# Reordering of the two layer-norm statistics chains on the scalar and vector engines

A Trainium2 kernel in raw Bass, reviewed for correctness before it was run.

## The reference

~~~python
import numpy as np
import jax
import jax.numpy as jnp
def _softmax(x, axis=-1):
    return jax.nn.softmax(x, axis=axis)
def _gelu(x):
    return jax.nn.gelu(x, approximate=True)
def _silu(x):
    return jax.nn.silu(x)
def _sigmoid(x):
    return jax.nn.sigmoid(x)
def _layernorm(x, axis=-1, eps=1e-05):
    m = jnp.mean(x, axis=axis, keepdims=True)
    v = jnp.var(x, axis=axis, keepdims=True)
    return (x - m) / jnp.sqrt(v + eps)
def _scatter_add(tgt, idx, src, axis=0):
    return tgt.at[idx].add(src)
def _segment_sum(src, seg, n):
    return jax.ops.segment_sum(src, seg, n)
kernel_name = 'mk_seq_postln_d1_jaxref_r4_fa5f1f'
def setup_inputs(seed: int=0):
    np.random.seed(seed)
    _w = jnp.asarray
    def _L0_attn_setup():
        import jax, jax.numpy as jnp
        import numpy as np
        D_MODEL = 256
        N_HEADS = 16
        D_LATENT = 64
        HEAD_DIM = D_MODEL // N_HEADS
        def apply_rope(x):
            B, T, H, D = x.shape
            inv_freq = 1.0 / 10000.0 ** (jnp.arange(0, D, 2, dtype=jnp.float32) / D)
            t = jnp.arange(T, dtype=jnp.float32)
            freqs = t[:, None] * inv_freq[None, :]
            sin_f = jnp.sin(freqs)[None, :, None, :]
            cos_f = jnp.cos(freqs)[None, :, None, :]
            x1, x2 = jnp.split(x, 2, axis=-1)
            return jnp.concatenate([x1 * cos_f - x2 * sin_f, x1 * sin_f + x2 * cos_f], axis=-1)
        key = jax.random.key(seed)
        ks = jax.random.split(key, 10)
        B, T = (4, 1024)
        s = lambda fan_in: 1.0 / np.sqrt(fan_in)
        return {'x': jax.random.normal(ks[0], (B, T, D_MODEL), dtype=jnp.float32), 'Wq': jax.random.normal(ks[1], (D_MODEL, D_MODEL), dtype=jnp.float32) * s(D_MODEL), 'bq': jnp.zeros((D_MODEL,), jnp.float32), 'Wdown': jax.random.normal(ks[2], (D_MODEL, D_LATENT), dtype=jnp.float32) * s(D_MODEL), 'bdown': jnp.zeros((D_LATENT,), jnp.float32), 'Wup': jax.random.normal(ks[3], (D_LATENT, 2 * D_MODEL), dtype=jnp.float32) * s(D_LATENT), 'bup': jnp.zeros((2 * D_MODEL,), jnp.float32), 'Wout': jax.random.normal(ks[4], (D_MODEL, D_MODEL), dtype=jnp.float32) * s(D_MODEL), 'bout': jnp.zeros((D_MODEL,), jnp.float32)}
    _L0_attn_in = _L0_attn_setup()
    def _L0_ffn_setup():
        import jax, jax.numpy as jnp
        import numpy as np
        CAPACITY_FACTOR = 0.5
        key = jax.random.key(seed)
        ks = jax.random.split(key, 5)
        B, S, D, F = (4, 1024, 256, 1024)
        scale_in = 1.0 / np.sqrt(D)
        scale_ff = 1.0 / np.sqrt(F)
        return {'hidden_states': jax.random.normal(ks[0], (B, S, D), dtype=jnp.float32), 'w_router': jax.random.normal(ks[1], (D,), dtype=jnp.float32) * scale_in, 'W1': jax.random.normal(ks[2], (D, F), dtype=jnp.float32) * scale_in, 'b1': jnp.zeros((F,), dtype=jnp.float32), 'W2': jax.random.normal(ks[3], (F, D), dtype=jnp.float32) * scale_ff, 'b2': jnp.zeros((D,), dtype=jnp.float32)}
    _L0_ffn_in = _L0_ffn_setup()
    _d = {'L0_attn_x': _L0_attn_in['x'], 'L0_attn_Wq': _L0_attn_in['Wq'], 'L0_attn_bq': _L0_attn_in['bq'], 'L0_attn_Wdown': _L0_attn_in['Wdown'], 'L0_attn_bdown': _L0_attn_in['bdown'], 'L0_attn_Wup': _L0_attn_in['Wup'], 'L0_attn_bup': _L0_attn_in['bup'], 'L0_attn_Wout': _L0_attn_in['Wout'], 'L0_attn_bout': _L0_attn_in['bout'], 'L0_ffn_w_router': _L0_ffn_in['w_router'], 'L0_ffn_W1': _L0_ffn_in['W1'], 'L0_ffn_b1': _L0_ffn_in['b1'], 'L0_ffn_W2': _L0_ffn_in['W2'], 'L0_ffn_b2': _L0_ffn_in['b2']}
    _x0 = _d['L0_attn_x']
    _d['L0_attn_x'] = jax.random.normal(jax.random.fold_in(jax.random.key(seed), 1), (8, 1024, 256), dtype=_x0.dtype)
    del _x0
    return _d
def reference(L0_attn_x, L0_attn_Wq, L0_attn_bq, L0_attn_Wdown, L0_attn_bdown, L0_attn_Wup, L0_attn_bup, L0_attn_Wout, L0_attn_bout, L0_ffn_w_router, L0_ffn_W1, L0_ffn_b1, L0_ffn_W2, L0_ffn_b2):
    def _L0_attn_ref(x, Wq, bq, Wdown, bdown, Wup, bup, Wout, bout):
        import jax, jax.numpy as jnp
        import numpy as np
        D_MODEL = 256
        N_HEADS = 16
        D_LATENT = 64
        HEAD_DIM = D_MODEL // N_HEADS
        def apply_rope(x):
            B, T, H, D = x.shape
            inv_freq = 1.0 / 10000.0 ** (jnp.arange(0, D, 2, dtype=jnp.float32) / D)
            t = jnp.arange(T, dtype=jnp.float32)
            freqs = t[:, None] * inv_freq[None, :]
            sin_f = jnp.sin(freqs)[None, :, None, :]
            cos_f = jnp.cos(freqs)[None, :, None, :]
            x1, x2 = jnp.split(x, 2, axis=-1)
            return jnp.concatenate([x1 * cos_f - x2 * sin_f, x1 * sin_f + x2 * cos_f], axis=-1)
        B, T, D = x.shape
        H, Dh = (N_HEADS, HEAD_DIM)
        q = x @ Wq + bq
        kv_latent = x @ Wdown + bdown
        kv = kv_latent @ Wup + bup
        q = q.reshape(B, T, H, Dh)
        kv = kv.reshape(B, T, H, 2 * Dh)
        k, v = jnp.split(kv, 2, axis=-1)
        q = apply_rope(q)
        k = apply_rope(k)
        att = jnp.einsum('bthd,btgd->bthg', q, k) / jnp.sqrt(jnp.float32(Dh))
        att = jax.nn.softmax(att, axis=-1)
        out = jnp.einsum('bthg,btgd->bthd', att, v)
        out = out.reshape(B, T, D)
        return out @ Wout + bout
    def _L0_ffn_ref(hidden_states, w_router, W1, b1, W2, b2):
        import jax, jax.numpy as jnp
        import numpy as np
        CAPACITY_FACTOR = 0.5
        B, S, D = hidden_states.shape
        k = int(S * CAPACITY_FACTOR)
        scores = jnp.einsum('bsd,d->bs', hidden_states, w_router)
        top_scores, top_idx = jax.lax.top_k(scores, k)
        weights = jax.nn.sigmoid(top_scores)
        selected = jnp.take_along_axis(hidden_states, top_idx[:, :, None], axis=1)
        h = jax.nn.gelu(jnp.einsum('bkd,df->bkf', selected, W1) + b1)
        processed = jnp.einsum('bkf,fd->bkd', h, W2) + b2
        update = weights[:, :, None] * processed
        def scatter_one(xb, ib, ub):
            return xb.at[ib].add(ub)
        output = jax.vmap(scatter_one)(hidden_states, top_idx, update)
        return output
    x = L0_attn_x
    x = _layernorm(x + _L0_attn_ref(x, L0_attn_Wq, L0_attn_bq, L0_attn_Wdown, L0_attn_bdown, L0_attn_Wup, L0_attn_bup, L0_attn_Wout, L0_attn_bout), axis=-1)
    x = _layernorm(x + _L0_ffn_ref(x, L0_ffn_w_router, L0_ffn_W1, L0_ffn_b1, L0_ffn_W2, L0_ffn_b2), axis=-1)
    return x
_drawn_inputs = setup_inputs
def setup_inputs(seed=0):
    import zlib
    import numpy as np
    out = dict(_drawn_inputs(seed))
    spreads = {'L0_attn_bq': (0.0, 0.1),
     'L0_attn_bdown': (0.0, 0.1),
     'L0_attn_bup': (0.0, 0.1),
     'L0_attn_bout': (0.0, 0.1),
     'L0_ffn_b1': (0.0, 0.517),
     'L0_ffn_b2': (0.0, 0.354)}
    factors = {}
    for name, (base, spread) in spreads.items():
        noise = np.random.default_rng([zlib.crc32(name.encode()), seed]).standard_normal(out[name].shape)
        drawn = base * np.exp(spread * noise) if base else spread * noise
        out[name] = jnp.asarray(drawn.astype(out[name].dtype))
    for name, factor in factors.items():
        out[name] = (out[name] * factor).astype(out[name].dtype)
    return out
~~~

## The kernel before

This version passed the check below.

Parts that the change does not touch are left out, as marked.

~~~python
from contextlib import ExitStack
import concourse.bass as bass
from concourse import mybir
F32 = mybir.dt.float32
BF16 = mybir.dt.bfloat16
U32 = mybir.dt.uint32
ALU = mybir.AluOpType
ACT = mybir.ActivationFunctionType
AX = mybir.AxisListType
P = 128
EPS = 1e-5
def build_layer(nc, xT, x, Wq, Wdown, bdown, Wup, Wout, biases, w_router, W1, b1, W2, out,
                x1_dram, score_dram, chosen_dram, proc_dram):
    N, D = out.shape
    H, DH = 16, D // 16
    L = Wdown.shape[1]
    F = W1.shape[1]
    S = 1024
    B = N // S
    TB = S // P
    K = S // 2
    SB_ = K // P
    KD = D // P
    FT = F // P
    PAIRS = H * H * DH
    ZROW = B * K
    TILES = B * TB
    QH_POOL = (8, 8, 10, 10, 12, 12, 12, 10)
    PG_POOL = (8, 8, 10, 10, 13, 12, 11, 10)
    SCALE = float(DH) ** -0.5
    with ExitStack() as ctx:
        def sb(name, shape, dt=F32):
            return ctx.enter_context(nc.sbuf_tensor(name, shape, dt))
        def ps(name):
            return ctx.enter_context(nc.psum_tensor(name, [P, 512], F32))
        def sem(name):
            return ctx.enter_context(nc.semaphore(name))
# ... lines 38 to 56 left out
        xT_sb = sb("xT_sb", [P, 4, KD, P])
        x_sb = sb("x_sb", [P, 4, D])
        latT_sb = sb("latT_sb", [L + 1, P])
        q_sb = sb("q_sb", [P, 2, D])
# ... lines 61 to 69 left out
        oT_sb = sb("oT_sb", [P, KD, P])
        resid = sb("resid", [P, D])
        total = sb("total", [P, 1])
        neg_mean = sb("neg_mean", [P, 1])
        square_junk = sb("square_junk", [P, D])
        square_sum = sb("square_sum", [P, 1])
        var_eps = sb("var_eps", [P, 1])
# ... lines 77 to 100 left out
        upd_gated = sb("upd_gated", [P, D])
        z_sb = sb("z_sb", [P, 2, D])
        z_total = sb("z_total", [P, 1])
        z_neg_mean = sb("z_neg_mean", [P, 2])
        z_square_sum = sb("z_square_sum", [P, 1])
        z_var_eps = sb("z_var_eps", [P, 2])
        z_rstd = sb("z_rstd", [P, 2])
        out_sb = sb("out_sb", [P, 2, D])
        psQ, psKV, psO0, psO1, psW, psF0, psF1, psR = [ps(n) for n in
            ("psQ", "psKV", "psO0", "psO1", "psW", "psF0", "psF1", "psR")]
        psO = [psO0, psO1]
        psF = [psF0, psF1]
        proj_loaded, rest_loaded, parts_loaded = sem("proj_loaded"), sem("rest_loaded"), sem("parts_loaded")
        xT_loaded = [sem(f"xT_loaded{i}") for i in range(4)]
        x_loaded = [sem(f"x_loaded{i}") for i in range(4)]
        x1_stored = [sem(f"x1_stored{i}") for i in range(4)]
        score_stored, row_loaded, batch_loaded = sem("score_stored"), sem("row_loaded"), sem("batch_loaded")
# ... lines 118 to 131 left out
        pv_pool, pv_dve, oT_made, oT_copied = sem("pv_pool"), sem("pv_dve"), sem("oT_made"), sem("oT_copied")
        attn_made, resid_ready, mean_ready = sem("attn_made"), sem("resid_ready"), sem("mean_ready")
        square_ready, var_ready, rstd_ready = sem("square_ready"), sem("var_ready"), sem("rstd_ready")
        x1_ready, score_ready = sem("x1_ready"), sem("score_ready")
        gated_ready, z_ready, zmean_ready = sem("gated_ready"), sem("z_ready"), sem("zmean_ready")
        zsquare_ready, zvar_ready, zrstd_ready = sem("zsquare_ready"), sem("zvar_ready"), sem("zrstd_ready")
        out_ready = sem("out_ready")
        score_kept, compared, ranked = sem("score_kept"), sem("compared"), sem("ranked")
        rank_added = sem("rank_added")
# ... lines 141 to 152 left out
        N_PROJ, N_REST = 5, 6
        N_ZERO = 1 + 2 * B * K // S
        QK, SM, PV, OUT, NORM = 1, 2, 3, 4, 5
        LAST = 3 * TB + 2
        FIRST = 4
# ... lines 158 to 181 left out
        def _(sp):
# ... lines 183 to 206 left out
            def step(b, t):
                T = b * TB + t
                if has(T, 0):
                    load_xT(T + 2, t + 2)
                if has(T, OUT - 1):
                    i = T - OUT + 1
                    c = (t - OUT + 1) % 4
                    wait_alone(sp, resid_ready, i - 3)
                    sp.dma_start(x_sb[:, c, :], x[bass.ds(i * P, P), :]).then_inc(x_loaded[c], 16)
                if has(T, LAST):
                    f = T - LAST
                    wait_alone(sp, z_ready, f - 1)
                    sp.dma_start(x1_back[:, t % 2, :], x1_dram[bass.ds(f * P, P), :]
                                 ).then_inc(x1_back_loaded[t % 2], 16)
                if has(T, LAST + 3):
                    f = T - LAST - 3
                    u = (t - 5) % 2
                    wait_alone(sp, out_ready, f + 1)
                    sp.dma_start(out[bass.ds(f * P, P), :], out_sb[:, u, :]).then_inc(out_stored[u], 16)
                if has(T, NORM):
                    i = T - NORM
                    c = (t - NORM) % 4
                    wait_alone(sp, x1_ready, i + 1)
                    sp.dma_start(x1_dram[bass.ds(i * P, P), :], x1_sb[:, c, :]).then_inc(x1_stored[c], 16)
                if batch(b, 1) and t == 4:
# ... lines 232 to 272 left out
        def _(pe):
            def bias_rows(acc, n):
                pe.matmul(acc[:, 0:D], ones_parts[:], bias_parts[:, n * D:(n + 1) * D], start=True, stop=False)
            def step(b, t):
                T = b * TB + t
                if has(T, 0):
# ... lines 279 to 292 left out
                    mm.then_inc(q_made, 1)
                if isinstance(T, int) and T == OUT:
                    pe.wait_ge(rest_loaded, 16 * N_REST)
                if has(T, OUT):
                    i = T - OUT
                    wait(pe, oT_copied, i + 1)
                    wait(pe, resid_ready, i)
                    bias_rows(psW, 1)
                    for a in range(KD):
                        mm = pe.matmul(psW[:, 0:D], oT_sb[:, a, :], wout_sb[:, a, :],
                                       start=False, stop=(a == KD - 1))
                    mm.then_inc(attn_made, 1)
                if has(T, 0):
                    wait(pe, lat_copied, T + 1)
                    pe.matmul(psKV[:], latT_sb[:], wup_sb[:], start=True, stop=True).then_inc(kv_made, 1)
                if batch(b, 2) and t == 2:
                    wait(pe, chosen_loaded, 16 * (b - 1))
                    wait(pe, proc_ready, (b - 2) * SB_)
                    for a in range(KD):
                        for s in range(SB_):
                            mm = pe.transpose(psF[a][:, s * P:(s + 1) * P], chosen_x[:, s, a * P:(a + 1) * P], ident[:])
                        mm.then_inc(chosenT_made, 1)
                if batch(b, 2):
                    for f in hidden_tiles(t):
                        n = (b - 2) * FT + f
                        wait(pe, hid_ready, n - 1)
                        if f < 2:
                            wait(pe, chosenT_copied, KD * (b - 1))
                        for a in range(KD):
                            mm = pe.matmul(psF[f % 2][:], w1_sb[:, a, f * P:(f + 1) * P], chosenT[:, a, :],
                                           start=(a == 0), stop=(a == KD - 1))
                        mm.then_inc(hid_made, 1)
                lag, slots = slot_tiles(t)
                if batch(b, lag):
                    for s in slots:
                        n = (b - lag) * SB_ + s
                        wait(pe, hid_ready, (b - lag + 1) * FT)
                        wait(pe, proc_ready, n - 1)
                        bias_rows(psF[s % 2], 2)
                        for f in range(FT):
                            mm = pe.matmul(psF[s % 2][:, 0:D], hidT[:, f, s * P:(s + 1) * P], w2_sb[:, f, :],
                                           start=False, stop=(f == FT - 1))
                        mm.then_inc(proc_made, 1)
                if has(T, PV):
                    i = T - PV
                    u = (t - PV) % 2
                    wait(pe, oT_copied, i)
                    for g in range(H):
                        if g == 0:
                            wait(pe, pv_pool, i + 1)
                        if g == PG_POOL[t]:
                            wait(pe, pv_dve, i + 1)
                        for a in range(KD):
                            mm = pe.matmul(psO[a][:, 0:P], pv_prod[:, u, g * D + a * P:g * D + (a + 1) * P], ident[:],
                                           start=(g == 0), stop=(g == H - 1), is_transpose=True)
                    mm.then_inc(oT_made, 1)
                if batch(b, 1) and compared_tiles(t):
                    for j in compared_tiles(t):
                        wait(pe, compared, TB * (b - 1) + j + 1)
                        if j == 0:
                            wait(pe, ranked, b - 1)
                        for n in range(TB):
                            mm = pe.matmul(psR[:, n:n + 1], beats[:, j % 2, n * P:(n + 1) * P], ones_col[:],
                                           start=(j == 0 and n == 0), stop=False, skip_group_check=True)
                        mm = pe.matmul(psR[:, j:j + 1], ties[:, j % 2, :], ones_col[:],
                                       start=False, stop=(j == TB - 1), skip_group_check=True)
                        mm.then_inc(rank_added, 1)
            pe.wait_ge(proj_loaded, 16 * N_PROJ)
            pe.wait_ge(consts_ready, 1)
            pe.wait_ge(dve_consts, 1)
            program(pe, step)
        @block.scalar
        def _(act):
            def step(b, t):
                T = b * TB + t
                if has(T, 0):
                    wait(act, lat_made, T + 1)
                    wait(act, kv_made, T)
                    nc.scalar.activation(latT_sb[0:L, :], psKV[0:L, 0:P], ACT.Identity, bias=bdown_sb[:]
                                         ).then_inc(lat_copied, 1)
                    wait(act, q_made, T + 1)
                    wait(act, qk_dve, T - 1)
                    wait(act, qk_pool, T - 1)
                    nc.scalar.activation(q_sb[:, t % 2, :], psQ[:, 0:D], ACT.Copy, scale=SCALE).then_inc(q_copied, 1)
                    wait(act, kv_made, T + 1)
                    wait(act, pv_dve, T - 3)
                    wait(act, pv_pool, T - 3)
                    nc.scalar.activation(kv_sb[:, t % 4, :], psKV[:], ACT.Copy).then_inc(kv_copied, 1)
                if has(T, LAST + 1):
                    f = T - LAST - 1
                    u = (t - 3) % 2
                    wait(act, upd_gathered[u], 16 * ((b - 3) * (TB // 2) + (t - 3) // 2 + 1))
                    if t == 3:
                        wait(act, last_gate, b - 2)
                    wait(act, z_ready, f)
                    n = (t - 3) % TB
                    nc.scalar.activation(upd_gated[:], upd[:, u, :], ACT.Copy, scale=gate[2][:, n:n + 1]
                                         ).then_inc(gated_ready, 1)
                if has(T, OUT):
                    i = T - OUT
                    wait(act, resid_ready, i + 1)
                    wait(act, x1_ready, i)
                    nc.scalar.activation(neg_mean[:], total[:], ACT.Copy, scale=-1.0 / D).then_inc(mean_ready, 1)
                    wait(act, mean_ready, i + 1)
                    wait(act, var_ready, i)
                    nc.scalar.activation(square_junk[:], resid[:], ACT.Square, bias=neg_mean[:],
                                         accum_out=square_sum[:]).then_inc(square_ready, 1)
                if has(T, LAST + 1):
                    wait(act, z_ready, f + 1)
                    wait(act, out_ready, f - 1)
                    nc.scalar.activation(z_neg_mean[:, u:u + 1], z_total[:], ACT.Copy, scale=-1.0 / D
                                         ).then_inc(zmean_ready, 1)
                    wait(act, zmean_ready, f + 1)
                    wait(act, zvar_ready, f)
                    if has(T, OUT):
                        wait(act, square_ready, i + 1)
                    nc.scalar.activation(square_junk[:], z_sb[:, u, :], ACT.Square, bias=z_neg_mean[:, u:u + 1],
                                         accum_out=z_square_sum[:]).then_inc(zsquare_ready, 1)
                if batch(b, 1) and t == 5:
                    wait(act, score_kept, b)
                    wait(act, gate_summed, b - 1)
                    nc.scalar.activation(gate_exp[:], score_old[:], ACT.Exp, scale=-1.0).then_inc(gate_exped, 1)
                if has(T, SM):
                    i = T - SM
                    wait(act, max_ready, i + 1)
                    wait(act, probs_ready, i)
                    for h in range(H):
                        e = nc.scalar.activation(expo[:, h * H:(h + 1) * H], logits[:, h * H:(h + 1) * H], ACT.Exp,
                                                 bias=neg_max[:, h:h + 1], accum_out=row_sum[:, h:h + 1])
                    e.then_inc(exp_ready, 1)
                if batch(b, 2):
                    if t == 2:
                        for a in range(KD):
                            wait(act, chosenT_made, KD * (b - 2) + a + 1)
                            wait(act, hid_made, (b - 2) * FT)
                            nc.scalar.activation(chosenT[:, a, :], psF[a][:], ACT.Copy).then_inc(chosenT_copied, 1)
                    for f in hidden_tiles(t):
                        wait(act, hid_made, (b - 2) * FT + f + 1)
                        wait(act, proc_made, (b - 2) * SB_)
                        nc.scalar.activation(hidT[:, f, :], psF[f % 2][:], ACT.Gelu_apprx_tanh,
                                             bias=b1_sb[:, f:f + 1]).then_inc(hid_ready, 1)
                lag, slots = slot_tiles(t)
                if batch(b, lag):
                    for s in slots:
                        wait(act, proc_made, (b - lag) * SB_ + s + 1)
                        wait(act, proc_stored[s % 2], 16 * ((b - lag) * (SB_ // 2) + s // 2))
                        nc.scalar.activation(proc_sb[:, s % 2, :], psF[s % 2][:, 0:D], ACT.Copy).then_inc(proc_ready, 1)
                if has(T, PV):
                    i = T - PV
                    wait(act, oT_made, i + 1)
                    wait(act, attn_made, i)
                    for a in range(KD):
                        o = nc.scalar.activation(oT_sb[:, a, :], psO[a][:, 0:P], ACT.Copy)
                    o.then_inc(oT_copied, 1)
            act.wait_ge(proj_loaded, 16 * N_PROJ)
            program(act, step)
        def heads(ap, h0, h1):
            return ap.rearrange("p (h d) -> p h d", h=H)[:, h0:h1, :].unsqueeze(2).broadcast_to([P, h1 - h0, H, DH])
        def qk_products(eng, t, h0, h1):
            u = t % 2
            keys = kv_sb[:, t % 4, :].rearrange("p (g e) -> p g e", g=H)[:, :, 0:DH]
            return eng.tensor_tensor(
                qk_prod[:, u, h0 * H * DH:h1 * H * DH].rearrange("p (h g d) -> p h g d", h=h1 - h0, g=H),
                heads(q_sb[:, u, :], h0, h1), keys.unsqueeze(1).broadcast_to([P, h1 - h0, H, DH]), ALU.mult)
        def pv_products(eng, t, g0, g1):
            u = t % 2
            weight = probs[:, u, :].rearrange("p (h g) -> p g h", h=H)[:, g0:g1, :]
            values = kv_sb[:, t % 4, :].rearrange("p (g e) -> p g e", g=H)[:, g0:g1, DH:2 * DH]
            return eng.tensor_tensor(
                pv_prod[:, u, g0 * H * DH:g1 * H * DH].rearrange("p (g h d) -> p g h d", g=g1 - g0, h=H),
                weight.unsqueeze(3).broadcast_to([P, g1 - g0, H, DH]),
                values.unsqueeze(2).broadcast_to([P, g1 - g0, H, DH]), ALU.mult)
        @block.gpsimd
        def _(pool):
            pool.memset(ident[:], 0.0).then_inc(pool_cleared, 1)
            pool.memset(after[:], 1.0).then_inc(pool_cleared, 1)
            pool.wait_ge(pool_cleared, 2)
            pool.affine_select(out=ident[:], in_=ident[:], compare_op=ALU.not_equal, fill=1.0, base=0,
                               pattern=[[-1, P]], channel_multiplier=1).then_inc(pool_cleared, 1)
            pool.affine_select(out=after[:], in_=after[:], compare_op=ALU.is_gt, fill=0.0, base=0,
                               pattern=[[1, P]], channel_multiplier=-1).then_inc(pool_cleared, 1)
            pool.wait_ge(pool_cleared, 4)
            pool.memset(minus_half[:], -0.5).then_inc(consts_ready, 1)
            pool.wait_ge(dve_consts, 1)
            pool.wait_ge(consts_ready, 1)
            def step(b, t):
                T = b * TB + t
                if has(T, PV):
                    i = T - PV
                    wait(pool, probs_ready, i + 1)
                    wait(pool, oT_made, i - 1)
                    pv_products(pool, t - PV, 0, PG_POOL[t]).then_inc(pv_pool, 1)
                if has(T, LAST):
                    f = T - LAST
                    if t == 2:
                        for c in range(2):
                            wait(pool, proc_stored[c], (b - 2) * (16 * SB_ // 2))
                        wait(pool, zero_stored, 16 * N_ZERO)
                        wait(pool, last_route, b - 2)
                    wait_alone(pool, gated_ready, f - 1)
                    n = (t - 2) % TB
                    pool.indirect_dma_start(upd[:, n % 2, :], None, proc_dram,
                                            bass.IndirectOffsetOnAxis(route[2][:, n:n + 1], 0)
                                            ).then_inc(upd_gathered[n % 2], 16)
                if has(T, QK):
                    i = T - QK
                    wait(pool, q_copied, i + 1)
                    wait(pool, kv_copied, i + 1)
                    wait(pool, logits_ready, 2 * (i - 1))
                    qk_products(pool, t - QK, 0, QH_POOL[t]).then_inc(qk_pool, 1)
                if has(T, OUT):
                    i = T - OUT
                    wait(pool, var_ready, i + 1)
                    wait(pool, x1_ready, i)
                    pool.tensor_tensor(rstd[:], var_eps[:], minus_half[:], ALU.pow).then_inc(rstd_ready, 1)
                if has(T, LAST + 2):
                    f = T - LAST - 2
                    c = (t - 4) % 2
                    wait(pool, zvar_ready, f + 1)
                    wait(pool, out_ready, f - 1)
                    pool.tensor_tensor(z_rstd[:, c:c + 1], z_var_eps[:, c:c + 1], minus_half[:], ALU.pow
                                       ).then_inc(zrstd_ready, 1)
                lag, scattered = scattered_tiles(t)
                if batch(b, lag) and scattered:
                    if t == 7:
                        wait(pool, routed, b)
                        wait(pool, batch_loaded, 16 * b)
                        wait_alone(pool, chosen_loaded, 16 * (b - 1))
                    for n in scattered:
                        pool.indirect_dma_start(chosen_dram, bass.IndirectOffsetOnAxis(rank_u[:, n:n + 1], 0),
                                                x1_batch[:, n, :], None, bounds_check=K - 1, oob_is_err=False
                                                ).then_inc(chosen_scattered, 16)
            program(pool, step)
        @block.vector
        def _(dve):
            dve.memset(latT_sb[L:L + 1, :], 1.0)
            dve.memset(ones_parts[:], 1.0)
            dve.memset(ones_col[:], 1.0)
            dve.memset(slot_base[:], float(-ZROW))
            dve.memset(zero_rows[:], 0.0).then_inc(dve_consts, 1)
            dve.wait_ge(proj_loaded, 16 * N_PROJ)
            dve.tensor_copy(bias_cut[:, 0, :], bias_sb[:]).then_inc(bias_step, 1)
            dve.wait_ge(bias_step, 1)
            dve.tensor_tensor(bias_rest[:], bias_sb[:], bias_cut[:, 0, :], ALU.subtract).then_inc(bias_step, 1)
            dve.wait_ge(bias_step, 2)
            dve.tensor_copy(bias_cut[:, 1, :], bias_rest[:]).then_inc(bias_step, 1)
            dve.wait_ge(bias_step, 3)
            dve.tensor_tensor(bias_rest[:], bias_rest[:], bias_cut[:, 1, :], ALU.subtract).then_inc(bias_step, 1)
            dve.wait_ge(bias_step, 4)
            dve.tensor_copy(bias_cut[:, 2, :], bias_rest[:]).then_inc(bias_step, 1)
            dve.wait_ge(consts_ready, 1)
            def reduce_logits(u, h0, h1):
                return dve.tensor_reduce(
                    logits[:, h0 * H:h1 * H],
                    qk_prod[:, u, h0 * H * DH:h1 * H * DH].rearrange("p (n d) -> p n d", d=DH), AX.X, ALU.add)
            def step(b, t):
                T = b * TB + t
                if batch(b, 3) and t == 2:
                    for c in range(2):
                        wait(dve, upd_gathered[c], (b - 3) * (16 * TB // 2))
                    wait(dve, kept_route, b - 2)
                    dve.tensor_copy(route[2][:], route[1][:]).then_inc(last_route, 1)
                if has(T, NORM):
                    i = T - NORM
                    c = (t - NORM) % 4
                    if isinstance(T, int) and T == NORM:
                        dve.wait_ge(rest_loaded, 16 * N_REST)
                    wait(dve, rstd_ready, i + 1)
                    wait(dve, x1_stored[c], 16 * (2 * b + (t - NORM) // 4))
                    dve.tensor_scalar(x1_sb[:, c, :], resid[:], neg_mean[:], rstd[:],
                                      ALU.add, ALU.mult).then_inc(x1_ready, 1)
                if has(T, LAST + 3):
                    f = T - LAST - 3
                    u = (t - 5) % 2
                    wait(dve, zrstd_ready, f + 1)
                    wait(dve, out_stored[u], 16 * ((b - 3) * (TB // 2) + (t - 5) // 2))
                    dve.tensor_scalar(out_sb[:, u, :], z_sb[:, u, :], z_neg_mean[:, u:u + 1],
                                      z_rstd[:, u:u + 1], ALU.add, ALU.mult).then_inc(out_ready, 1)
                if has(T, NORM):
                    wait(dve, x1_ready, i + 1)
                    wait(dve, score_ready, i)
                    if t == NORM:
                        wait(dve, score_kept, b)
                    n = (t - NORM) % TB
                    dve.tensor_tensor_reduce(out=score_junk[:], in0=x1_sb[:, c, :], in1=router_sb[:], scale=1.0,
                                             scalar=0.0, op0=ALU.mult, op1=ALU.add,
                                             accum_out=score_new[:, n:n + 1]).then_inc(score_ready, 1)
                if batch(b, 1) and t == 4:
                    wait(dve, score_ready, TB * b)
                    wait(dve, score_stored, 16 * (b - 1))
                    wait(dve, gate_exped, b - 1)
                    wait(dve, compared, TB * (b - 1))
                    dve.tensor_copy(score_old[:], score_new[:]).then_inc(score_kept, 1)
                if has(T, OUT):
                    i = T - OUT
                    c = (t - OUT) % 4
                    wait(dve, attn_made, i + 1)
                    wait(dve, x_loaded[c], 16 * (2 * b + (t - OUT) // 4 + 1))
                    wait(dve, x1_ready, i)
                    wait(dve, mean_ready, i)
                    dve.scalar_tensor_tensor(out=resid[:], in0=psW[:, 0:D], scalar=1.0, in1=x_sb[:, c, :],
                                             op0=ALU.mult, op1=ALU.add, accum_out=total[:]).then_inc(resid_ready, 1)
                if has(T, LAST + 1):
                    f = T - LAST - 1
                    u = (t - 3) % 2
                    wait(dve, gated_ready, f + 1)
                    wait(dve, x1_back_loaded[u], 16 * ((b - 3) * (TB // 2) + (t - 3) // 2 + 1))
                    wait(dve, out_ready, f - 1)
                    wait(dve, zmean_ready, f)
                    dve.scalar_tensor_tensor(out=z_sb[:, u, :], in0=x1_back[:, u, :], scalar=2.0, in1=upd_gated[:],
                                             op0=ALU.mult, op1=ALU.add, accum_out=z_total[:]).then_inc(z_ready, 1)
                if has(T, SM):
                    i = T - SM
                    wait(dve, exp_ready, i)
                    wait(dve, qk_dve, i + 1)
                    reduce_logits((t - SM) % 2, QH_POOL[t - 1], H).then_inc(logits_ready, 1)
                    wait(dve, qk_pool, i + 1)
                    reduce_logits((t - SM) % 2, 0, QH_POOL[t - 1]).then_inc(logits_ready, 1)
                if has(T, SM):
                    wait(dve, logits_ready, 2 * (T - SM + 1))
                    dve.tensor_reduce(neg_max[:], logits[:].rearrange("p (h g) -> p h g", h=H), AX.X, ALU.max,
                                      negate=True).then_inc(max_ready, 1)
                if has(T, PV):
                    i = T - PV
                    wait(dve, probs_ready, i + 1)
                    wait(dve, oT_made, i - 1)
                    pv_products(dve, t - PV, PG_POOL[t], H).then_inc(pv_dve, 1)
                if has(T, QK):
                    i = T - QK
                    wait(dve, q_copied, i + 1)
                    wait(dve, kv_copied, i + 1)
                    wait(dve, logits_ready, 2 * (i - 1))
                    qk_products(dve, t - QK, QH_POOL[t], H).then_inc(qk_dve, 1)
                if batch(b, 1) and compared_tiles(t):
                    if t == 4:
                        wait(dve, row_loaded, 16 * b)
                    for j in compared_tiles(t):
                        own = score_old[:, j:j + 1]
                        wait(dve, rank_added, TB * (b - 1) + j - 1)
                        dve.tensor_scalar(beats[:, j % 2, 0:(j + 1) * P], score_row[:, 0:(j + 1) * P], own, None,
                                          ALU.is_lt)
                        if j < TB - 1:
                            dve.tensor_scalar(beats[:, j % 2, (j + 1) * P:S], score_row[:, (j + 1) * P:S], own, None,
                                              ALU.is_le)
                        dve.scalar_tensor_tensor(out=ties[:, j % 2, :], in0=score_row[:, j * P:(j + 1) * P], scalar=own,
                                                 in1=after[:], op0=ALU.is_equal, op1=ALU.mult).then_inc(compared, 1)
                if batch(b, 2) and t == 7:
                    wait(dve, last_route, b - 2)
                    wait(dve, last_gate, b - 2)
                    dve.tensor_copy(gate[1][:], gate[0][:])
                    dve.tensor_copy(route[1][:], route[0][:]).then_inc(kept_route, 1)
                if batch(b, 1) and t == 7:
                    r = 3 * (b - 1)
                    wait(dve, rank_added, TB * b)
                    wait(dve, chosen_scattered, 16 * TB * (b - 1))
                    dve.tensor_copy(rank_f[:], psR[:, 0:TB]).then_inc(ranked, 1)
                    wait(dve, gate_exped, b)
                    dve.tensor_scalar(gate_sum[:], gate_exp[:], 1.0, None, ALU.add).then_inc(gate_summed, 1)
                    wait(dve, ranked, b)
                    dve.tensor_scalar(chosen[:], rank_f[:], float(K), None, ALU.is_lt)
                    dve.tensor_scalar(route_f[:], rank_f[:], slot_base[:], None, ALU.add).then_inc(rank_step, 1)
                    dve.tensor_copy(rank_u[:], rank_f[:])
                    dve.tensor_scalar(slot_base[:], slot_base[:], float(K), None, ALU.add)
                    wait(dve, rank_step, r + 1)
                    dve.tensor_tensor(route_f[:], route_f[:], chosen[:], ALU.mult).then_inc(rank_step, 1)
                    wait(dve, gate_summed, b)
                    wait(dve, kept_route, b - 1)
                    dve.reciprocal(gate[0][:], gate_sum[:])
                    wait(dve, rank_step, r + 2)
                    dve.tensor_scalar(route[0][:], route_f[:], float(ZROW), None, ALU.add).then_inc(rank_step, 1)
                    wait(dve, rank_step, r + 3)
                    dve.tensor_copy(rank_f[:], route_f[:]).then_inc(routed, 1)
                if has(T, SM):
                    i = T - SM
                    wait(dve, exp_ready, i + 1)
                    dve.reciprocal(row_inv[:], row_sum[:]).then_inc(inv_ready, 1)
                if has(T, OUT):
                    wait(dve, square_ready, T - OUT + 1)
                    dve.tensor_scalar(var_eps[:], square_sum[:], 1.0 / D, EPS, ALU.mult, ALU.add).then_inc(var_ready, 1)
                if has(T, LAST + 1):
                    wait(dve, zsquare_ready, f + 1)
                    wait(dve, zrstd_ready, f - 1)
                    dve.tensor_scalar(z_var_eps[:, u:u + 1], z_square_sum[:], 1.0 / D, EPS, ALU.mult, ALU.add
                                      ).then_inc(zvar_ready, 1)
                if has(T, SM):
                    wait(dve, inv_ready, i + 1)
                    wait(dve, pv_pool, i - 1)
                    wait(dve, pv_dve, i - 1)
                    dve.tensor_tensor(probs[:, (t - SM) % 2, :].rearrange("p (h g) -> p h g", h=H),
                                      expo[:].rearrange("p (h g) -> p h g", h=H),
                                      row_inv[:].unsqueeze(2).broadcast_to([P, H, H]), ALU.mult
                                      ).then_inc(probs_ready, 1)
                if batch(b, 3) and t == 2:
                    wait(dve, gated_ready, (b - 3) * TB)
                    dve.tensor_copy(gate[2][:], gate[1][:]).then_inc(last_gate, 1)
            program(dve, step)
_WEIGHTS = ["Wq", "Wdown", "bdown", "Wup", "Wout", "biases", "w_router", "W1", "b1", "W2"]
def kernel(L0_attn_x, L0_attn_Wq, L0_attn_bq, L0_attn_Wdown, L0_attn_bdown, L0_attn_Wup, L0_attn_bup, L0_attn_Wout,
           L0_attn_bout, L0_ffn_w_router, L0_ffn_W1, L0_ffn_b1, L0_ffn_W2, L0_ffn_b2):
    import numpy as np
    import concourse.bacc as bacc
    from concourse.bass_utils import run_bass_kernel_spmd
    Bn, Sn, Dn = L0_attn_x.shape
    x = np.asarray(L0_attn_x).reshape(Bn * Sn, Dn)
    xT = x.reshape(Bn * Sn // P, P, Dn // P, P).transpose(0, 3, 2, 1).reshape(Bn * Sn, Dn)
    pad = np.zeros((2 * P, Dn), x.dtype)
    arrays = {
        "xT": np.ascontiguousarray(np.concatenate([xT, pad])), "x": np.ascontiguousarray(np.concatenate([x, pad])),
        "Wq": L0_attn_Wq, "Wdown": L0_attn_Wdown,
# ... lines 702 to 709 left out
    ap = {k: nc.dram_tensor(k, v.shape, mybir.dt.from_np(v.dtype), kind="ExternalInput").ap()
          for k, v in arrays.items()}
    out = nc.dram_tensor("out", (Bn * Sn, Dn), F32, kind="ExternalOutput").ap()
    x1_dram = nc.dram_tensor("x1_dram", (Bn * Sn, Dn), F32, kind="Internal").ap()
    score_dram = nc.dram_tensor("score_dram", (1, Sn), F32, kind="Internal").ap()
    chosen_dram = nc.dram_tensor("chosen_dram", (Sn // 2, Dn), F32, kind="Internal").ap()
    proc_dram = nc.dram_tensor("proc_dram", (Bn * Sn // 2 + 1, Dn), F32, kind="Internal").ap()
# ... lines 717 to 720 left out
~~~

## The change

The change lets the second layer norm's statistics, for the tile with lag `LAST + 1`, run on the scalar engine ahead of the first norm's statistics for the tile with lag `OUT`. On the vector engine it moves the `resid` add behind the `z_sb` add and the two logit reductions, so that the vector engine does not sit waiting for the output projection while other work is ready. The scratch tile `square_junk` is still shared. Its two writers are ordered by `square_ready` and `zsquare_ready`, turned round to fit the new order.

~~~diff
--- before.py
+++ after.py
@@ -387,28 +387,29 @@
                     wait(act, z_ready, f)
                     n = (t - 3) % TB
                     nc.scalar.activation(upd_gated[:], upd[:, u, :], ACT.Copy, scale=gate[2][:, n:n + 1]
                                          ).then_inc(gated_ready, 1)
+                if has(T, LAST + 1):
+                    wait(act, z_ready, f + 1)
+                    wait(act, out_ready, f - 1)
+                    nc.scalar.activation(z_neg_mean[:, u:u + 1], z_total[:], ACT.Copy, scale=-1.0 / D
+                                         ).then_inc(zmean_ready, 1)
+                    wait(act, zmean_ready, f + 1)
+                    wait(act, zvar_ready, f)
+                    wait(act, square_ready, T - OUT)
+                    nc.scalar.activation(square_junk[:], z_sb[:, u, :], ACT.Square, bias=z_neg_mean[:, u:u + 1],
+                                         accum_out=z_square_sum[:]).then_inc(zsquare_ready, 1)
                 if has(T, OUT):
                     i = T - OUT
                     wait(act, resid_ready, i + 1)
                     wait(act, x1_ready, i)
                     nc.scalar.activation(neg_mean[:], total[:], ACT.Copy, scale=-1.0 / D).then_inc(mean_ready, 1)
                     wait(act, mean_ready, i + 1)
                     wait(act, var_ready, i)
+                    if has(T, LAST + 1):
+                        wait(act, zsquare_ready, f + 1)
                     nc.scalar.activation(square_junk[:], resid[:], ACT.Square, bias=neg_mean[:],
                                          accum_out=square_sum[:]).then_inc(square_ready, 1)
-                if has(T, LAST + 1):
-                    wait(act, z_ready, f + 1)
-                    wait(act, out_ready, f - 1)
-                    nc.scalar.activation(z_neg_mean[:, u:u + 1], z_total[:], ACT.Copy, scale=-1.0 / D
-                                         ).then_inc(zmean_ready, 1)
-                    wait(act, zmean_ready, f + 1)
-                    wait(act, zvar_ready, f)
-                    if has(T, OUT):
-                        wait(act, square_ready, i + 1)
-                    nc.scalar.activation(square_junk[:], z_sb[:, u, :], ACT.Square, bias=z_neg_mean[:, u:u + 1],
-                                         accum_out=z_square_sum[:]).then_inc(zsquare_ready, 1)
                 if batch(b, 1) and t == 5:
                     wait(act, score_kept, b)
                     wait(act, gate_summed, b - 1)
                     nc.scalar.activation(gate_exp[:], score_old[:], ACT.Exp, scale=-1.0).then_inc(gate_exped, 1)
@@ -582,17 +583,8 @@
                     wait(dve, score_stored, 16 * (b - 1))
                     wait(dve, gate_exped, b - 1)
                     wait(dve, compared, TB * (b - 1))
                     dve.tensor_copy(score_old[:], score_new[:]).then_inc(score_kept, 1)
-                if has(T, OUT):
-                    i = T - OUT
-                    c = (t - OUT) % 4
-                    wait(dve, attn_made, i + 1)
-                    wait(dve, x_loaded[c], 16 * (2 * b + (t - OUT) // 4 + 1))
-                    wait(dve, x1_ready, i)
-                    wait(dve, mean_ready, i)
-                    dve.scalar_tensor_tensor(out=resid[:], in0=psW[:, 0:D], scalar=1.0, in1=x_sb[:, c, :],
-                                             op0=ALU.mult, op1=ALU.add, accum_out=total[:]).then_inc(resid_ready, 1)
                 if has(T, LAST + 1):
                     f = T - LAST - 1
                     u = (t - 3) % 2
                     wait(dve, gated_ready, f + 1)
@@ -607,8 +599,17 @@
                     wait(dve, qk_dve, i + 1)
                     reduce_logits((t - SM) % 2, QH_POOL[t - 1], H).then_inc(logits_ready, 1)
                     wait(dve, qk_pool, i + 1)
                     reduce_logits((t - SM) % 2, 0, QH_POOL[t - 1]).then_inc(logits_ready, 1)
+                if has(T, OUT):
+                    i = T - OUT
+                    c = (t - OUT) % 4
+                    wait(dve, attn_made, i + 1)
+                    wait(dve, x_loaded[c], 16 * (2 * b + (t - OUT) // 4 + 1))
+                    wait(dve, x1_ready, i)
+                    wait(dve, mean_ready, i)
+                    dve.scalar_tensor_tensor(out=resid[:], in0=psW[:, 0:D], scalar=1.0, in1=x_sb[:, c, :],
+                                             op0=ALU.mult, op1=ALU.add, accum_out=total[:]).then_inc(resid_ready, 1)
                 if has(T, SM):
                     wait(dve, logits_ready, 2 * (T - SM + 1))
                     dve.tensor_reduce(neg_max[:], logits[:].rearrange("p (h g) -> p h g", h=H), AX.X, ALU.max,
                                       negate=True).then_inc(max_ready, 1)
~~~

## The check

The check is the build for the chip, then a run in the instruction-level simulator with its race detector on. The run must end, and the outputs must be finite and agree with the reference within bounds. The ways it can end:

A. it passes
B. a data race: two accesses to the same memory (SBUF, PSUM or DRAM) that nothing orders, a PSUM bank conflict among them
C. a semaphore race: a wait that different increments can meet, or an increment or clear that is not ordered with a wait and can change what the wait sees
D. deadlock or hang: instructions wait on each other for ever, whether the build finds the cycle, the simulator stops, or the run times out
E. NaN or inf turns up in an output or on the way
F. wrong values: finite, but they differ from the reference by more than the check allows
G. a read of memory that was never written or still holds another tile's data, or an access out of bounds
H. the build refuses the kernel: no space, an operand or instruction that the hardware rules do not allow, or a check of the builder such as low-precision accumulation
I. the chip stops the program with an error

## The review, before the run

**`square_junk`, the only buffer whose ordering changed.** Its writers are the z Square and the OUT Square, both on the scalar engine and both semaphore-ordered.
- At step T the z Square follows the OUT Square of step T-1. OUT Squares run from T = 4, so T - 4 of them come before step T, and `wait(act, square_ready, T - OUT)` is the right count. At T = 27 it asks for 23, and steps 4 to 26 give 23.
- The OUT Square then follows the z Square of the same step through `wait(act, zsquare_ready, f + 1)`, guarded by `has(T, LAST + 1)`. `f` is set in the block above.
- Consecutive z Squares are ordered by `zvar_ready, f`, and consecutive OUT Squares by `var_ready, i`.

No race is seen here.

**The same wait over the drain.** `B` = 8 and `TB` = 8, so there are 64 tiles. The z block runs for T = 27 to 90 and the OUT block only for T = 4 to 67. `square_ready` therefore ends at 64.
- The old code put its wait under `if has(T, OUT):`, so it vanished once OUT had drained. The new line stands under `has(T, LAST + 1)` alone.
- At T = 68 it asks for 64, which is met. At T = 69 (b = 8, t = 5, f = 42) it asks for 65. At T = 90 it would ask for 86.
- No increment can follow, because the only `.then_inc(square_ready, 1)` is in the OUT block.
- The scalar engine would stop there. The vector engine would stop at `wait(dve, zsquare_ready, f + 1)`, and the z tiles from 41 on would not finish.

This closes safely only if the unseen helper `wait` clamps its value to the number of increments. Nothing visible suggests that. The other lagged waits shown sit under a guard that keeps their counts reachable, and the old guard here did the same. The lower side is harmless, since T - OUT is at least 23. This line deserves the least trust.

**`has` at the top.** `load_xT(T + 2, t + 2)` with a two-tile pad of `xT` fits `has(T, 0)` ending at T = 63. The lag conditions therefore do have an upper end, and the drain is real.

**`resid`, `total`, `psW` after the move.** `resid` is rewritten after `x1_ready, i`, which implies that the previous Square and `rstd` are done. `total` waits for `mean_ready, i`. The tensor engine refills `psW` only after `resid_ready, i`. `x_sb` is reloaded after `resid_ready, i - 3`. All are semaphores, so the program order that was dropped carried none of them.

**`z_sb`, `z_total`, `z_neg_mean`, `z_square_sum`.** These are covered by `out_ready, f - 1`, `zmean_ready, f` and `zvar_ready, f`, all unchanged. Safe.

**Steady-state cycles.** On the vector engine, z needs `gated_ready, f + 1`, which the scalar engine issues before any moved block. The logit reductions need `exp_ready, i` and the QK products of the step before. `resid` needs `attn_made`, which rests on `oT_copied` from the step before. On the scalar engine, `neg_mean` needs `resid_ready`, and Exp needs `max_ready`, which comes after `resid` on the vector engine. No loop was found for T up to 68.

**Python names.** The moved OUT block sets `i` and `c`. The next SM block uses `T - SM`, and PV sets `i` again. `u` and `f` from the z block reach `z_var_eps` untouched. On the scalar engine, SM sets its own `i`.

**Numerics, shapes and space.** Operands, shapes and dtypes are the same, and nothing new is allocated. No build rule or uninitialised read comes in.

Chances: A 5%, B 3%, C 1%, D 88%, E 0.5%, F 1%, G 0.5%, H 0.5%, I 0.5%.

Forecast: D

## The result

The version deadlocked.

~~~text
DeadlockException: Deadlock detected!
simulate(): machine quiescent with 42 timeline(s) still parked — deadlock:
  core 0 I-3716: parked on DeviceAcquire { device: Engine { engine: PE, component: WAIT_STAGE }, role: OTHER, parts: DeviceParts { mask: 65535, mode: 0 } }
  core 0 I-3716: parked on SemWait { wait: SyncWait { sync_type: semaphore, id: 182, ant_name: Some("hid_ready"), wait_mode: sem_ge_imm, wait_value: Some(53), wait_reg: None }, receive_overhead_ns: 29 }
  core 0 I-3717: parked on DeviceAcquire { device: Engine { engine: PE, component: WAIT_STAGE }, role: OTHER, parts: DeviceParts { mask: 65535, mode: 0 } }
  core 0 I-3719: parked on DeviceAcquire { device: Engine { engine: PE, component: WAIT_STAGE }, role: OTHER, parts: DeviceParts { mask: 65535, mode: 0 } }
  core 0 I-3720: parked on DeviceAcquire { device: Engine { engine: PE, component: WAIT_STAGE }, role: OTHER, parts: DeviceParts { mask: 65535, mode: 0 } }
  core 0 I-3722: parked on DeviceAcquire { device: Engine { engine: PE, component: WAIT_STAGE }, role: OTHER, parts: DeviceParts { mask: 65535, mode: 0 } }
  core 0 I-3723: parked on DeviceAcquire { device: Engine { engine: PE, component: WAIT_STAGE }, role: OTHER, parts: DeviceParts { mask: 65535, mode: 0 } }
  core 0 I-3724: parked on DeviceAcquire { device: Engine { engine: PE, component: WAIT_STAGE }, role: OTHER, parts: DeviceParts { mask: 65535, mode: 0 } }
  core 0 I-3725: parked on DeviceAcquire { device: Engine { engine: PE, component: WAIT_STAGE }, role: OTHER, parts: DeviceParts { mask: 65535, mode: 0 } }
  core 0 I-3732: parked on DeviceAcquire { device: Engine { engine: PE, component: ISSUE_QUEUE }, role: OTHER, parts: DeviceParts { mask: 65535, mode: 0 } }
  core 0 I-5878: parked on DeviceAcquire { device: Engine { engine: Activation, component: WAIT_STAGE }, role: OTHER, parts: DeviceParts { mask: 65535, mode: 0 } }
  core 0 I-5878: parked on SemWait { wait: SyncWait { sync_type: semaphore, id: 156, ant_name: Some("square_ready"), wait_mode: sem_ge_imm, wait_value: Some(65), wait_reg: None },
~~~

## The repair

A later version passed the same check. Against the failing version:

~~~diff
--- before.py
+++ after.py
@@ -96,18 +96,19 @@
         chosenT = sb("chosenT", [P, KD, K])
         hidT = sb("hidT", [P, FT, K])
         proc_sb = sb("proc_sb", [P, 2, D])
         x1_back = sb("x1_back", [P, 2, D])
         upd = sb("upd", [P, 2, D])
         upd_gated = sb("upd_gated", [P, D])
         z_sb = sb("z_sb", [P, 2, D])
         z_total = sb("z_total", [P, 1])
         z_neg_mean = sb("z_neg_mean", [P, 2])
+        z_square_junk = sb("z_square_junk", [P, D])
         z_square_sum = sb("z_square_sum", [P, 1])
         z_var_eps = sb("z_var_eps", [P, 2])
         z_rstd = sb("z_rstd", [P, 2])
         out_sb = sb("out_sb", [P, 2, D])
         psQ, psKV, psO0, psO1, psW, psF0, psF1, psR = [ps(n) for n in
             ("psQ", "psKV", "psO0", "psO1", "psW", "psF0", "psF1", "psR")]
         psO = [psO0, psO1]
         psF = [psF0, psF1]
         proj_loaded, rest_loaded, parts_loaded = sem("proj_loaded"), sem("rest_loaded"), sem("parts_loaded")
@@ -389,30 +390,29 @@
                     nc.scalar.activation(upd_gated[:], upd[:, u, :], ACT.Copy, scale=gate[2][:, n:n + 1]
                                          ).then_inc(gated_ready, 1)
                 if has(T, LAST + 1):
                     wait(act, z_ready, f + 1)
                     wait(act, out_ready, f - 1)
                     nc.scalar.activation(z_neg_mean[:, u:u + 1], z_total[:], ACT.Copy, scale=-1.0 / D
                                          ).then_inc(zmean_ready, 1)
                     wait(act, zmean_ready, f + 1)
                     wait(act, zvar_ready, f)
-                    wait(act, square_ready, T - OUT)
-                    nc.scalar.activation(square_junk[:], z_sb[:, u, :], ACT.Square, bias=z_neg_mean[:, u:u + 1],
+                    wait(act, zsquare_ready, f)
+                    nc.scalar.activation(z_square_junk[:], z_sb[:, u, :], ACT.Square, bias=z_neg_mean[:, u:u + 1],
                                          accum_out=z_square_sum[:]).then_inc(zsquare_ready, 1)
                 if has(T, OUT):
                     i = T - OUT
                     wait(act, resid_ready, i + 1)
                     wait(act, x1_ready, i)
                     nc.scalar.activation(neg_mean[:], total[:], ACT.Copy, scale=-1.0 / D).then_inc(mean_ready, 1)
                     wait(act, mean_ready, i + 1)
                     wait(act, var_ready, i)
-                    if has(T, LAST + 1):
-                        wait(act, zsquare_ready, f + 1)
+                    wait(act, square_ready, i)
                     nc.scalar.activation(square_junk[:], resid[:], ACT.Square, bias=neg_mean[:],
                                          accum_out=square_sum[:]).then_inc(square_ready, 1)
                 if batch(b, 1) and t == 5:
                     wait(act, score_kept, b)
                     wait(act, gate_summed, b - 1)
                     nc.scalar.activation(gate_exp[:], score_old[:], ACT.Exp, scale=-1.0).then_inc(gate_exped, 1)
                 if has(T, SM):
                     i = T - SM
                     wait(act, max_ready, i + 1)
~~~

## Which parts matter

Each of these was run through the same check:

- only the part of the repair at lines 105 to 105 (from `z_square_sum = sb("z_square_sum", [P, 1])`) of the failing version: deadlocked, as before
- only the part of the repair at lines 408 to 409 (from `if has(T, LAST + 1):`) of the failing version: deadlocked, as before
- the repair without its part at lines 398 to 399 (from `wait(act, square_ready, T - OUT)`) of the failing version: deadlocked, as before
- the repair without its part at lines 408 to 409 (from `if has(T, LAST + 1):`) of the failing version: passed the check

## Why

**The fault.** The change moved the scalar engine's z block ahead of the OUT block and replaced its wait under `if has(T, OUT):` by a bare `wait(act, square_ready, T - OUT)`, guarded only by `if has(T, LAST + 1):`. The only increment of `square_ready` in the printed code is `accum_out=square_sum[:]).then_inc(square_ready, 1)`, which stands under `has(T, OUT)`. The two guards end at different steps.

**The arithmetic.** The input has 8 x 1024 rows, so B = 8, TB = 8 and there are 64 tiles.
- With OUT = 4, the OUT block runs for T = 4 to 67 and raises `square_ready` 64 times.
- With LAST + 1 = 27, the z block runs for T = 27 to 90.
- At T = 68 the wait asks for 64, which the Square of step 67 supplies.
- At T = 69 (b = 8, t = 5, f = 42) it asks for 65, which nothing will ever supply.

The tool's line matches: the Activation engine is parked on `square_ready` with `wait_value: Some(65)`. In the printed scalar-engine code no other line waits on that semaphore. `has` itself is left out, but a 65th OUT Square in step 68 would have let the wait pass.

**What follows from it.** This is not a cycle between engines. The scalar engine is both the waiter and the only signaller, and its last signalling instruction (step 67) lies before the wait (step 69) in its own stream.

The other parked engine printed, PE, follows from this. `hid_ready` is raised by the scalar engine's Gelu, which stands after the z block in each step. The 53 comes from `wait(pe, hid_ready, n - 1)`, so n = 54, which is b = 8 and f = 6 with FT = 8. PE waits for a Gelu that sits behind the stuck wait.

**Why the earlier version passed.** Its wait on `square_ready` stood under `if has(T, OUT):` and asked for `i + 1`, the increment issued just before it in the same step. It disappeared when OUT drained.

**The repair.** The runs of parts decide.
- Lines 398 to 399 remove the fault: without them the repair deadlocks as before. They send the z Square to `z_square_junk` and wait for `zsquare_ready, f`. The z Squares of earlier steps supply that count up to f = 63 at T = 90.
- Line 105 allocates the tile those lines name. Alone it still deadlocks.
- Lines 408 to 409 are not needed. Alone they still deadlock, and the repair without them passed. The wait they replace, `zsquare_ready, f + 1`, was always reachable, because the z Square comes earlier in the same step.

This is a cure, not a silencing. With separate scratch tiles the two Squares write no common tile, so the z Square no longer needs a wait on `square_ready`.

The move of the `resid` add on the vector engine is not the cause: the repair leaves it as it is and passes.

A smaller repair that keeps one tile would guard the wait with `if has(T, OUT + 1):`, so that it ends at T = 68 asking for 64 (not run).

**Not settled.** The message is cut, so it does not show where the vector, GPSIMD and sync engines were parked.

## On a chip

It would hang on a chip too: the scalar engine would wait for a 65th increment that no instruction makes, and the run would end in a timeout. The count rests on the code, and the Trainium skill's page on debugging hangs names unsatisfiable semaphore waits as a cause of kernel hangs.

## The review in hindsight

The review was right, and its forecast was D. The deciding step was to follow the new wait past the steady state into the drain: "At T = 69 (b = 8, t = 5, f = 42) it asks for 65. At T = 90 it would ask for 86." It then named the single increment and the guard it stands under. The tool printed exactly that semaphore and value. Comparing the lost `if has(T, OUT):` with the remaining `has(T, LAST + 1)` also explained why the old code had been safe.

One statement was firmer than the code shown allows: "The vector engine would stop at `wait(dve, zsquare_ready, f + 1)`". In the vector engine's code the `compared_tiles(t)` block comes earlier in the step and waits on `rank_added` from PE, which was itself parked. The vector engine may therefore have stopped before that line. `compared_tiles` is left out and the printed message shows no vector entry, so the place is open. It does not touch the forecast.

## What to carry to other kernels

When blocks of a software pipeline are reordered and a wait is rewritten for the new order, compare the guard of the wait with the guard of the increment at both ends of the run. A count that is right in every steady step can pass the final total once the signalling stage has drained, so put the last trips into the formula. If two chains are tied only by a shared scratch tile, giving each its own tile removes the need for the cross wait, which can then be taken out, as the repair here did; the writes to each tile still need their own order.
